# A change to a kernel

A Trainium2 kernel in raw Bass. Each change is traced through the code before it is run; then its result is given, and at the end why.

## The kernel

This version passes the check below. Parts that the changes do not touch are left out, as marked.

~~~python
import math
from contextlib import ExitStack
import concourse.bass as bass
from concourse import mybir
F32 = mybir.dt.float32
BF16 = mybir.dt.bfloat16
F16 = mybir.dt.float16
I32 = mybir.dt.int32
I16 = mybir.dt.int16
ALU = mybir.AluOpType
ACT = mybir.ActivationFunctionType
AX = mybir.AxisListType
P = 128
GT = 5
GE = GT * P
CG = 4
CT = CG * GT
W = 32
WT = 6
CP = CT * WT
WC = 96
R = 3
WN = 3
TS = 80
SPARES = 16
EPS = 1e-5
NOWHERE = 20000.0
DB = 9
def gnn_kernel(nc, x, src, dst, edge_attr, w_gcn, b_gcn, gamma, beta, u, w1, b1, w2, b2, w3, b3, out):
# ... lines 30 to 32 left out
    BC = NC // P
    NB = -(-N // P)
    CHUNKS = -(-NB // BC)
    FB = N // P
    TAILN = N - FB * P
    S = -(-E // (R * CT * P))
    STEPS = S
    GB = S * CG
    CC = R * S
# ... lines 42 to 44 left out
    KEYS = NB * WN
    MAIN = TS * (STEPS - 1)
    TILES = MAIN + SPARES
    MC = -(-MAIN // P)
    GC = -(-N // (WN * P))
# ... lines 50 to 63 left out
    with ExitStack() as ctx:
        def sb(name, shape, dt=F32, scope=ctx):
            return scope.enter_context(nc.sbuf_tensor(name, shape, dt))
        def bank(name, shape, scope):
            return scope.enter_context(nc.psum_tensor(name, shape, F32))
        def sem(name, scope):
            return scope.enter_context(nc.semaphore(name))
# ... lines 71 to 77 left out
        src_copied = sem("src_copied", ctx)
# ... lines 79 to 85 stand in the diff
        slot_now = sb("slot_now", [P, R, S])
# ... lines 87 to 91 left out
        iota_c = sb("iota_c", [P, WC])
        iota_w = sb("iota_w", [P, W])
# ... lines 94 to 127 left out
        before = sb("before", [P, GC + 1])
# ... lines 129 to 141 left out
        groups_below, ones_16, ident_16, ident_part, ident_far = (
# ... lines 143 to 150 stand in the diff
            link(v.scalar_tensor_tensor(out=size[:, 0:1], in0=size[:, 0:1], scalar=math.sqrt(N) * 1.01,
# ... lines 152 to 162 left out
        def choose_spares(v, link, spare_shift, spare_hot, chosen):
            whole = [P, GC, SPARES]
# ... lines 165 to 208 left out
        def turn_spares(pe, ps_keys, ps_lows, keyed, turned_back):
            pe.wait_ge(keyed, 1)
            pe.transpose(ps_keys[:, 0:SPARES], spare_keys[:], ident[0:SPARES, 0:SPARES])
            pe.transpose(ps_lows[:, 0:SPARES], spare_lows[:], ident[0:SPARES, 0:SPARES]).then_inc(turned_back, 1)
        def save_spares(v, ps_keys, ps_lows, turned_back):
# ... lines 214 to 219 stand in the diff
        HOTS = 4
        iota_deg = sb("iota_deg", [P, WT, CT], I16, degree)
# ... lines 222 to 231 left out
        hot_ready, counted, low_made, placed_deg, deg_step = (
            sem(f"deg_{n}", degree) for n in "hot counted low_made placed step".split())
        BATCHES = CC // DB
        def make_hot(v, b):
# ... lines 236 to 242 stand in the diff
            link(v.tensor_copy(node_int[:, 0, :], deg_node[:]))
# ... lines 244 to 247 left out
        def make_low(v, r):
            whole = [CP, P, S]
            return v.tensor_tensor(low_hot[r][:], node_low[:, r * S:(r + 1) * S].unsqueeze(1).to_broadcast(whole),
                                   iota_node[:], ALU.is_equal)
        def make_blocks(v, r):
            whole = [CP, NB, S]
            return v.tensor_tensor(block_hot[:, r], node_block[:, r * S:(r + 1) * S].unsqueeze(1).to_broadcast(whole),
                                   iota_node[:, 0:NB, :], ALU.is_equal)
        def weigh_blocks(v, r):
            whole = [CP, NB, S]
# ... lines 258 to 276 left out
        with ExitStack() as scope:
# ... lines 278 to 350 left out
            with nc.Block() as block:
# ... lines 352 to 380 left out
                def _(pool):
# ... lines 382 to 408 left out
                    for r in range(R):
                        whole = [GB, WT, CG, GT]
# ... lines 411 to 440 left out
                    for c in BY_POOL:
                        for k in range(width(c)):
                            n = c * BC + k
# ... lines 444 to 449 stand in the diff
                    pool.memset(acc[:, 1, NB * P:], 0.0)
                    pool.wait_ge(consts, CONSTS)
                @block.vector
                def _(v):
# ... lines 454 to 562 left out
                    for c in range(8, CHUNKS):
                        ins = bn_part(c)
                    link(ins)
                    v.bn_aggr(bn[:, 0:2], bstats[:].rearrange("p c k -> p (c k)")).then_inc(bn_ok, 1)
                    begin_pass(v, link)
                    v.wait_ge(placed_deg, CC)
                    v.tensor_tensor(dinv[:], dinv[:], ps_x[:, 0:NB], ALU.add)
                @block.scalar
                def _(act):
                    def save_turn(k):
                        act.wait_ge(turned, k + 1)
                        if k < R:
                            act.copy(drel[:, k * GB:(k + 1) * GB].rearrange("p g t -> p t g"), turn[k % 2][:, 0:GT, 0:GB])\
                               .then_inc(turn_read, 1)
                        else:
                            act.copy(rel[:, k - R], turn[k % 2][:, 0:GT, 0:GB]).then_inc(turn_read, 1)
# ... lines 579 to 708 left out
                        def _(v):
                            for s in (hot_ready, counted, low_made, placed_deg, deg_step):
                                v.sem_clear(s)
                            v.tensor_scalar(iota_deg[:], iota_deg[:], float(WT), None, ALU.add)
                            v.tensor_scalar(deg_node[:], deg_node[:], float(WT), None, ALU.add)
                    with nc.Block() as block:
                        @block.vector
                        def _(v):
                            link = chained(v, deg_step)
                            low_nodes(v, link)
                            for b in range(BATCHES):
                                make_hot(v, b)
                            for r in range(R):
                                make_low(v, r)
                                ins = make_blocks(v, r)
                            link(ins)
                            weigh_degrees(v, link, ps_tally)
                            v.wait_ge(placed_deg, CC)
                            v.tensor_tensor(dinv[:], dinv[:], ps_degree[:, 0:NB], ALU.add)
# ... lines 728 to 749 left out
        attr = sb("attr", [P, R * CG, GE])
        w1_sb = sb("w1_sb", [P, 3, P])
        w2_sb, w3_sb, b3_rows = (sb(n, [P, P]) for n in ("w2_sb", "w3_sb", "b3_rows"))
        attr_in = [sem(f"attr_in{k}", ctx) for k in range(R)]
        mlp_in, x_loaded = sem("mlp_in", ctx), sem("x_loaded", ctx)
# ... lines 755 to 765 left out
        ROWS = 3
        KB = 4
# ... lines 768 to 789 left out
        def normalize_chunk(act, c):
            for k in range(width(c)):
                n = c * BC + k
# ... lines 793 to 809 stand in the diff
            whole = [P, OCT // 2, P, 2]
            v.tensor_tensor(lo_hot[:, held],
                            src_lo[:, tiles].rearrange("p (b c) -> p b c", c=2).unsqueeze(2).to_broadcast(whole),
                            iota_lo[:].unsqueeze(1).to_broadcast(whole), ALU.is_equal)
            whole = [P, OCT // 2, KEYS, 2]
# ... lines 815 to 829 stand in the diff
# ... lines 830 to 840 left out
            ps_rows = [bank(f"ps_rows{k}", [P, BC, P], scope) for k in range(ROWS)]
            ps_self = [bank(f"ps_self{k}", [P, NC], scope) for k in range(2)]
            ps_plan = bank("ps_plan", [P, 512], scope)
            ps_keys, ps_lows = (bank(n, [P, KB * P], scope) for n in ("ps_keys", "ps_lows"))
# ... lines 845 to 876 left out
            with nc.Block() as block:
                @block.gpsimd
                def _(pool):
                    def gather_sources(k):
                        if k == 0:
                            pool.wait_ge(begins_ok, 1)
                            pool.wait_ge(src_copied, 48)
                        pool.indirect_dma_start(src_raw[:, k, :], None, src_elements,
                                                bass.IndirectOffsetOnAxis(ap=begin_int[:, k:k + 1], axis=0))\
                            .then_inc(src_in[k // KB], 16)
                    pool.wait_ge(affine, 1)
                    for c in range(SCALED_AHEAD):
                        scale(pool, c)
                    for k in range(MC):
# ... lines 891 to 896 stand in the diff
# ... lines 897 to 900 left out
                        if c >= ROWS:
                            pe.wait_ge(low_ready, c - ROWS + 1)
# ... lines 903 to 906 left out
                    def turn_self(c):
                        pe.wait_ge(low_ready, c + 1)
# ... lines 909 to 943 left out
                    for c in range(CHUNKS + 2):
# ... lines 945 to 951 left out
                        if c == 5:
                            pe.wait_ge(column_saved, 1)
# ... lines 954 to 960 stand in the diff
                        if c == 10:
                            turn_keys(1)
                        if c == 11:
                            turn_bases(pe, plan_base, spares_bounded, spares_based)
# ... lines 965 to 970 stand in the diff
# ... lines 971 to 984 left out
                    def save_low(b):
# ... lines 986 to 988 left out
                        act.copy(low_16[:, b % 2, 0:held(b), :], low_int[:, b % 2, 0:held(b), :]).then_inc(lows_ok, 1)
                    def save_keys(b):
# ... lines 991 to 993 left out
                        act.copy(key[:, part], key_bank(b)[:, 0:n])
                        act.copy(src_lo[:, part], low_bank(b)[:, 0:n]).then_inc(keys_saved, 1)
                    for c in range(CHUNKS + 2):
# ... lines 997 to 1002 stand in the diff
# ... lines 1003 to 1011 left out
# ... lines 1012 to 1017 stand in the diff
# ... lines 1018 to 1081 left out
                    for c in range(CHUNKS):
# ... lines 1083 to 1105 left out
                        if c == 9:
                            bound_spares(v, link, plan_spare, spares_summed, spares_bounded)
                        if c == 11:
                            save_bases(v, plan_base, spares_based)
                        if c == 12:
                            split_sources(2)
                    split_sources(3)
                    v.wait_ge(keys_saved, 1)
                    hot_of_tiles(v, 0, 0)
                    split_sources(4)
# ... lines 1116 to 1132 stand in the diff
        OCTS = TS // OCT
        QUADS = TS // QUAD
# ... lines 1135 to 1137 left out
        SUM_AT, SHORT_SUM_AT, LATE_SUM_AT = 24, 10, 56
        PLACE_AT, SHORT_PLACE_AT, LATE_PLACE_AT = 40, 15, 72
        PARTS = 2 * NB
        SHORT = 17
        LATE = SHORT + 1
        SHORT_PART = [range(PARTS * j // (SPARES - LAG), PARTS * (j + 1) // (SPARES - LAG)) for j in range(SPARES - LAG)]
        QUICK = 40
        QUICK_PART = [range(PARTS * j // QUICK, PARTS * (j + 1) // QUICK) for j in range(QUICK)]
# ... lines 1146 to 1151 stand in the diff
        def octs_before(s):
            return OCTS * s if s <= SHORT else OCTS * (s - 1) + SPARES // OCT
        def first_tile(s):
            return MAIN if s == SHORT else TS * (s - (s > SHORT))
        with ExitStack() as scope:
            counts_sb = [sb(f"counts_sb{k}", [P, NB, SLOTS], F16, scope) for k in range(2)]
            place_hot = sb("place_hot", [P, R, WC], scope=scope)
            sums_sb = sb("sums_sb", [P, R, P], scope=scope)
# ... lines 1160 to 1162 left out
            ps_sums = bank("ps_sums", [P, 512], scope)
            ps_place = bank("ps_place", [P, 512], scope)
            (pass_step, built, saved, multiplied, taken, summed, sums_saved, place_hots, placed, added,
             last_in, spare_added) = (sem(n, scope) for n in (
                "pass_step built saved multiplied taken summed sums_saved place_hots placed added "
                "last_in spare_added").split())
            (spares_chosen, spares_summed, spares_bounded, spares_based, spare_in, spares_keyed, spares_turned) = (
                sem(f"pass_{n}", scope) for n in (
                "spares_chosen spares_summed spares_bounded spares_based spare_in spares_keyed spares_turned").split())
            (x_lead, lead_step, lead_turned, lead_relu_ok, lead_added, lead_pooled, lead_var_ok, lead_root_ok, lead_norm_ok) = (
                sem(f"lead_{n}", scope) for n in "x step turned relu_ok added pooled var_ok root_ok norm_ok".split())
# ... lines 1174 to 1178 left out
            with nc.Fori(0, passes) as slot_pass:
                with nc.If(slot_pass > 0):
# ... lines 1181 to 1197 stand in the diff
                            pool.dma_reset()
                            for s in (attr_hots, sums_saved, place_hots, placed, added,
                                      spare_added, spares_bounded, spare_in):
                                pool.sem_clear(s)
                        @block.vector
                        def _(v):
# ... lines 1204 to 1209 stand in the diff
                        @block.tensor
                        def _(pe):
                            sum_spares(pe, pass_bank[0], pass_scratch[1], spares_chosen, spares_summed)
# ... lines 1213 to 1218 stand in the diff
                            v.tensor_scalar(iota_w[:], iota_w[:], float(W), None, ALU.add)
                            v.memset(key[:, 0:MAIN], NOWHERE)
                            v.tensor_scalar(slot_node[:], slot_node[:], float(W), None, ALU.add)
                            link(v.tensor_scalar(before[:], before[:], -float(SPARES), None, ALU.add))
                            begin_pass(v, link)
                            choose_spares(v, link, *pass_scratch, spares_chosen)
                            bound_spares(v, link, pass_bank[0], spares_summed, spares_bounded)
                            save_bases(v, pass_bank[1], spares_based)
# ... lines 1227 to 1232 stand in the diff
                            @block.sync
# ... lines 1234 to 1241 stand in the diff
                                    pe.sem_clear(s)
                            @block.scalar
                            def _(act):
                                for s in (multiplied, lead_turned, lead_var_ok, lead_norm_ok):
                                    act.sem_clear(s)
                            @block.gpsimd
                            def _(pool):
                                pool.dma_reset()
                                for s in (attr_hots, sums_saved, place_hots, placed, added,
                                          spare_added):
                                    pool.sem_clear(s)
                            @block.vector
                            def _(v):
                                for s in (pass_step, lead_step, lead_pooled, lead_root_ok):
                                    v.sem_clear(s)
                                link = chained(v, pass_step)
                                v.memset(key[:], NOWHERE)
                                v.tensor_scalar(slot_now[:], slot_now[:], -float(WC), None, ALU.add)
                                link(v.tensor_scalar(starts[:], starts[:], float(WC), None, ALU.add))
                                v.tensor_scalar(starts_int[:], starts[:], float(N), None, ALU.min)
                        with nc.Block() as block:
                            @block.vector
                            def _(v):
                                first_hots_of_pass(v)
# ... lines 1266 to 1287 stand in the diff
                        @block.gpsimd
                        def _(pool):
                            for n in range(PLACES):
# ... lines 1291 to 1297 stand in the diff
                                pool.wait_ge(lead_relu_ok, c + 1)
                                pool.tensor_tensor(chunk(x_again, c), chunk(x_again, c), lead_relu[:, c * NC:(c + 1) * NC],
                                                   ALU.add).then_inc(lead_pooled, 1)
                        @block.scalar
                        def _(act):
                            def save_quad(s, k):
                                n = quads_before(s) + k
                                act.wait_ge(built, n + 1)
                                if k == 0 and s >= 2:
                                    act.wait_ge(multiplied, s - 1)
# ... lines 1308 to 1311 left out
                            def save_sums(s):
                                act.wait_ge(summed, R * (s + 1))
                                if s >= 1:
# ... lines 1315 to 1323 stand in the diff
                            for c in range(LEAD):
                                act.wait_ge(lead_turned, c + 1)
# ... lines 1326 to 1330 left out
                            act.wait_ge(lead_var_ok, 1)
                            take_root(act, GROUPS[0], lead_root_ok)
                            act.wait_ge(lead_norm_ok, 1)
# ... lines 1334 to 1336 left out
                        def _(v):
                            regs = [[v.alloc_register(f"start{k}_{j}") for j in range(R)] for k in range(2)]
                            base_regs = [v.alloc_register(f"base{j}") for j in range(SPARE_ADDS)]
                            def make_oct(s, b):
                                n = octs_before(s) + b
                                if n >= HELD:
                                    v.wait_ge(built, OCT // QUAD * (n - HELD + 1))
                                first = first_tile(s) + b * OCT
                                hot_of_tiles(v, n % HELD, first)
                            def make_attr_hot(a):
# ... lines 1347 to 1353 stand in the diff
                                    v.wait_ge(spare_added, min(SPARES, (s + 1 - LATE) * SPARE_ADDS))
# ... lines 1355 to 1360 left out
                            def take_spares():
                                v.wait_ge(multiplied, SHORT + 1)
                                v.wait_ge(taken, SHORT)
# ... lines 1364 to 1375 left out
                            def add_spares(s):
                                first = (s - LATE - 1) * SPARE_ADDS
                                v.wait_ge(taken, s - 1)
                                v.load(base_regs, base_int[0:1, first:first + SPARE_ADDS])
                                for j in range(SPARE_ADDS):
                                    if first + j >= 1:
                                        v.wait_ge(spare_added, first + j)
                                    start = v.snap(base_regs[j], min_val=0, max_val=N)
                                    win = acc[:, 0, bass.ds(start, WN)]
# ... lines 1385 to 1391 stand in the diff
                            for s in range(STEPS):
                                load_starts(s)
                                if s == SHORT:
                                    make_oct(s, 0)
# ... lines 1396 to 1415 stand in the diff
                                    if 0 < s - LATE <= SPARES // SPARE_ADDS and b == 5:
# ... lines 1417 to 1420 left out
                            v.wait_ge(x_lead, 16 * LEAD)
# ... lines 1422 to 1436 left out
                        def _(pe):
                            def build_tile(quads, octs, q, first, offset, tiles=TS):
# ... lines 1439 to 1443 left out
                                if q % OCT == OCT - 2 and q + 2 < tiles:
                                    pe.wait_ge(hots, octs + q // OCT + 2)
# ... lines 1446 to 1450 left out
                            def multiply(side, parts, tiles=TS):
                                product = ps_product[side][:, 0:tiles * WN].rearrange("p (n t) -> p n t", n=WN)
                                counts = counts_sb[side][:].rearrange("p h (n t) -> p h n t", n=WN)[:, :, :, 0:tiles]
                                for part in parts:
                                    h, low = divmod(part, 2)
                                    ins = pe.matmul(ps_product[side][:, 0:SLOTS] if tiles == TS else product, table_sb[:, h, low, :],
                                                    counts_sb[side][:, h, :] if tiles == TS else counts[:, h], start=(part == 0),
# ... lines 1458 to 1472 stand in the diff
                                if before == 2:
                                    pe.wait_ge(attr_in[1], s * 16 + 16)
                                if before == 1:
# ... lines 1476 to 1506 stand in the diff
                                    elif q >= LAG and not first:
# ... lines 1508 to 1517 stand in the diff
                                    build_tile(quads_before(s), octs_before(s), q, False, octs_before(s), SPARES)
                                    if q < LAG:
                                        multiply(side, PART[TS - LAG + q])
                                    if q == SHORT_SUM_AT - 1:
                                        pe.wait_ge(attr_hots, s * R + R)
                                    if q == LAG:
                                        pe.wait_ge(taken, s - 2)
                                    ready_to_sum(s, False, SHORT_SUM_AT - q)
                                    ready_to_place(s, False, SHORT_PLACE_AT - q)
# ... lines 1527 to 1535 stand in the diff
                            with pe.Fori(2, (SHORT + 1) // 2) as i:
                                step(i, 1, 3)
                                step(i, 0, 4)
                            short_step()
# ... lines 1540 to 1548 stand in the diff
                            pe.wait_ge(saved, quads_before(s))
                            pe.wait_ge(taken, s - 2)
                            pe.wait_ge(spare_added, SPARES)
                            for c in range(LEAD):
# ... lines 1553 to 1555 left out
                                ins.then_inc(lead_turned, 1)
# ... lines 1557 to 1582 left out
                def _(sp):
                    sp.wait_ge(zeroed, 1)
                    sp.dma_start(xs[0:TAILN, FB, :], x[FB * P:N, :]).then_inc(tail_in, 16)
                    for c in range(CHUNKS):
                        sp.wait_ge(y_ready, c + 1)
                        rows_of = y_ring[:, c % 2, :].rearrange("p (b f) -> p b f", b=BC)
                        if c < CHUNKS - 1:
                            sp.dma_start(out_full[:, c * BC:(c + 1) * BC, :], rows_of).then_inc(y_out[c % 2], 16)
                        else:
                            sp.dma_start(out[FB * P:FB * P + TAIL_EVEN, :], rows_of[0:TAIL_EVEN, 0, :])\
                              .then_inc(y_out[c % 2], 16)
                            sp.dma_start(out[FB * P + TAIL_EVEN:N, :], rows_of[TAIL_EVEN:TAILN, 0, :])\
                              .then_inc(last_out, 16)
                    for k in range(2):
                        sp.wait_ge(y_out[k], 16 * ((CHUNKS - k + 1) // 2))
                    sp.wait_ge(last_out, 16)
# ... lines 1599 to 1764 left out
~~~

## The check

Each version is built for the chip and then run in the instruction-level simulator with its race detector on. The run must end, and the outputs must be finite and agree with the reference within bounds. A version can fail by a data race, a semaphore race, a deadlock, NaN or inf, wrong values, a read of memory that it has not written, or a refusal by the build. The simulator fills memory that was never written with NaN and refuses most reads of bytes that still belong to an earlier tile. The race detector takes semaphore waits and drains, with what follows from them, as order. Queue order serves between TensorE's matmuls and transposes, except in the row-tile case below; on another engine it does not order a compute instruction's write after an earlier compute instruction's read, whatever the distance. It also counts as data races, when nothing orders them, two engines on one PSUM bank and 32-partition quadrant, reads included; two matmuls from different row tiles of one tiling mode into one bank and quadrant; and two Pool instructions in which different Q7 cores both read or both write the same 16 partitions, the cores being counted from each operand's start partition. A wait on an engine's compute instruction covers its earlier compute instructions. Most reads of SBUF or PSUM bytes last written under another tensor's name are refused, padding included.

## Change 1, to the kernel above

~~~diff
--- before.py
+++ after.py
@@ -79,7 +79,8 @@
         dinv = sb("dinv", [P, NB])
         acc = sb("acc", [P, 2, AW])
         rel = sb("rel", [P, R, GT, GB], I16)
-        drel = sb("drel", [P, R * GB, GT], I16)
+        drel_flat = sb("drel", [P, R * GB * GT], I16)
+        drel = drel_flat[:].rearrange("p (g t) -> p g t", t=GT)
         src_lo = sb("src_lo", [P, TILES], F16)
         key = sb("key", [P, TILES], F16)
         slot_node = sb("slot_node", [P, R, S])
@@ -143,8 +144,6 @@
             sb(n, [P, P], F16) for n in ("groups_below", "ones_16", "ident_16", "ident_part", "ident_far"))
         FAR = 1000.0
         SPLIT = 11
-        def flat(tile):
-            return tile[:].rearrange("p g t -> p (g t)")
         def find_scale(v, link):
             v.scalar_tensor_tensor(out=size[:, 0:1], in0=GAMMA, scalar=-1.0, in1=GAMMA, op0=ALU.mult, op1=ALU.max)
             link(v.scalar_tensor_tensor(out=size[:, 1:2], in0=BETA, scalar=-1.0, in1=BETA, op0=ALU.mult, op1=ALU.max))
@@ -214,6 +213,25 @@
             v.wait_ge(turned_back, 1)
             v.tensor_copy(key[:, MAIN:TILES], ps_keys[:, 0:SPARES])
             v.tensor_copy(src_lo[:, MAIN:TILES], ps_lows[:, 0:SPARES])
+        EARLY = 2
+        LATER = STEPS - EARLY
+        attr_hot = sb("attr_hot", [P, R, GT, CG, W])
+        early_hots, early_summed, early_saved = (sem(n, ctx) for n in ("early_hots", "early_summed", "early_saved"))
+        early_in = [sem(f"early_in{r}", ctx) for r in range(R)]
+        early_sums = drel_flat[:, 0:2 * EARLY * R * P].bitcast(F32)\
+            .rearrange("p (e j f) -> p e j f", e=EARLY, j=R)
+        def set_of_place(s):
+            return s + EARLY if s < LATER else s - LATER
+        def hot_of_attr(engine, s, r, made):
+            whole = [P, GT, CG, W]
+            engine.tensor_tensor(attr_hot[:, r], rel[:, r, :, s * CG:(s + 1) * CG].unsqueeze(3).to_broadcast(whole),
+                                 iota_w[:].unsqueeze(1).unsqueeze(1).to_broadcast(whole), ALU.is_equal)\
+                  .then_inc(made, 1)
+        def early_hot(engine, e):
+            for r in range(R):
+                if e >= 1:
+                    engine.wait_ge(early_summed, (e - 1) * R + r + 1)
+                hot_of_attr(engine, e, r, early_hots)
         h_t = acc[:, 0, 0:NB * P]
         xs = acc[:, 1, 0:NB * P].rearrange("p (b f) -> p b f", f=P)
         degree = ExitStack()
@@ -236,7 +254,7 @@
             if b >= HOTS:
                 v.wait_ge(counted, DB * (b - HOTS + 1))
             whole = [P, DB, WT, CT]
-            offsets = flat(drel)[:, b * DB * CT:(b + 1) * DB * CT].rearrange("p (c k) -> p c k", k=CT)
+            offsets = drel_flat[:, b * DB * CT:(b + 1) * DB * CT].rearrange("p (c k) -> p c k", k=CT)
             v.tensor_tensor(hot[b % HOTS][:], offsets.unsqueeze(2).to_broadcast(whole),
                             iota_deg[:].unsqueeze(1).to_broadcast(whole), ALU.is_equal).then_inc(hot_ready, 1)
         def low_nodes(v, link):
@@ -444,6 +462,8 @@
                             ins = pool.tensor_scalar(h_of(c, k), xs[:, n, :], rstd[:, n:n + 1],
                                                      shift[:, n:n + 1], ALU.mult, ALU.add)
                         ins.then_inc(h_by_pool, 1)
+                    pool.wait_ge(turn_read, 2 * R)
+                    early_hot(pool, 0)
                     for c in range(CHUNKS):
                         h_is_ready(pool, c)
                         pool.memset(acc[:, 1, c * NC:c * NC + width(c) * P], 0.0)
@@ -793,17 +813,38 @@
                 ins = act.activation(h2_ring[:, c % 2, k * P:(k + 1) * P], x_again[:, n, :], ACT.Relu,
                                      scale=rstd[:, n:n + 1], bias=shift[:, n:n + 1])
             return ins
-        def load_attr(sp, a, groups):
+        def load_attr(sp, a, groups, landed):
             c, r = divmod(a, R)
             first = (r * GB + c * CG) * GE
             sp.dma_start(attr[:, r * CG:r * CG + groups, :],
                          edge_attr[first:first + groups * GE, :].rearrange("(g p t) f -> p g (t f)", p=P, t=GT))\
-              .then_inc(attr_in[r], 16)
+              .then_inc(landed[r], 16)
+        def load_early(sp):
+            for e in range(1, EARLY):
+                for r in range(R):
+                    sp.wait_ge(early_summed, (e - 1) * R + r + 1)
+                    load_attr(sp, e * R + r, CG, early_in)
+            for r in range(R):
+                sp.wait_ge(early_summed, (EARLY - 1) * R + r + 1)
+                load_attr(sp, EARLY * R + r, CG, attr_in)
+        def sum_set(pe, sums, j, summed_up):
+            for t in range(GT):
+                for g in range(CG):
+                    ins = pe.matmul(sums[g * W:(g + 1) * W, j * P:(j + 1) * P], attr_hot[:, j, t, g, :],
+                                    attr[:, j * CG + g, t * P:(t + 1) * P], start=(t == 0), stop=(t == GT - 1))
+            ins.then_inc(summed_up, 1)
+        def sum_early(pe, e, sums):
+            for j in range(R):
+                pe.wait_ge(early_hots, e * R + j + 1)
+                pe.wait_ge(early_in[j], 16 * (e + 1))
+                sum_set(pe, sums, j, early_summed)
+        def save_early(act, e, sums):
+            act.wait_ge(early_summed, (e + 1) * R)
+            act.copy(early_sums[:, e].rearrange("p j f -> p (j f)"), sums[:, 0:R * P]).then_inc(early_saved, 1)
         OCT = 8
         HELD = 4
         lo_hot = sb("lo_hot", [P, HELD, OCT // 2, P, 2], BF16)
         key_hot = sb("key_hot", [P, HELD, OCT // 2, KEYS, 2], BF16)
-        attr_hot = sb("attr_hot", [P, R, GT, CG, W])
         hots, attr_hots = sem("hots", ctx), sem("attr_hots", ctx)
         def hot_of_tiles(v, held, first):
             tiles = slice(first, first + OCT)
@@ -815,15 +856,9 @@
             v.tensor_tensor(key_hot[:, held],
                             key[:, tiles].rearrange("p (b c) -> p b c", c=2).unsqueeze(2).to_broadcast(whole),
                             iota_key[:].unsqueeze(1).to_broadcast(whole), ALU.is_equal).then_inc(hots, 1)
-        def hot_of_attr(v, s, r):
-            whole = [P, GT, CG, W]
-            v.tensor_tensor(attr_hot[:, r], rel[:, r, :, s * CG:(s + 1) * CG].unsqueeze(3).to_broadcast(whole),
-                            iota_w[:].unsqueeze(1).unsqueeze(1).to_broadcast(whole), ALU.is_equal).then_inc(attr_hots, 1)
         def first_hots_of_pass(v):
             for b in range(HELD):
                 hot_of_tiles(v, b, b * OCT)
-            for r in range(R):
-                hot_of_attr(v, 0, r)
         KEY_BATCHES = -(-MC // KB)
         with ExitStack() as scope:
             spare_shift, spare_hot = (sb(n, [P, GC, SPARES], scope=scope) for n in ("spare_shift", "spare_hot"))
@@ -891,6 +926,7 @@
                         gather_sources(k)
                     gather_spares(pool, spares_bounded, spare_in)
                     pool.memset(acc[:, 0, NB * P:], 0.0)
+                    early_hot(pool, 1)
                 @block.tensor
                 def _(pe):
                     def turn_rows(c):
@@ -954,7 +990,10 @@
                             pe.matmul(plan_before, groups_below[:], over_16[:], start=True, stop=False)
                             pe.matmul(plan_before, of_column[:], upto_one[:], start=False, stop=True)\
                               .then_inc(before_ready, 1)
+                        if c == 5:
+                            sum_early(pe, 0, ps_lows)
                         if c == 7:
+                            pe.wait_ge(early_saved, 1)
                             turn_keys(0)
                         if c == 8:
                             sum_spares(pe, plan_spare, spare_hot[:], spares_chosen, spares_summed)
@@ -965,6 +1004,8 @@
                     for b in range(2, KEY_BATCHES):
                         turn_keys(b)
                     turn_spares(pe, spare_keys_at, spare_lows_at, spares_keyed, spares_turned)
+                    pe.wait_ge(low_ready, CHUNKS)
+                    sum_early(pe, 1, ps_rows[0][:].rearrange("p b f -> p (b f)"))
                 @block.scalar
                 def _(act):
                     act.wait_ge(kept, 1)
@@ -997,6 +1038,7 @@
                         if c < CHUNKS:
                             save_high(c)
                         if c == 6:
+                            save_early(act, 0, ps_lows)
                             save_low(0)
                         if c >= 2:
                             save_self(c - 2)
@@ -1012,6 +1054,7 @@
                     save_low(4)
                     save_keys(3)
                     save_keys(4)
+                    save_early(act, 1, ps_rows[0][:].rearrange("p b f -> p (b f)"))
                 @block.vector
                 def _(v):
                     link = chained(v, bn_link)
@@ -1116,17 +1159,16 @@
                     key_spares(v, link, spare_in, spares_keyed)
                     for b in range(1, HELD):
                         hot_of_tiles(v, b, b * OCT)
-                    for r in range(R):
-                        hot_of_attr(v, 0, r)
                     save_spares(v, spare_keys_at, spare_lows_at, spares_turned)
                 @block.sync
                 def _(sp):
                     for a in range(R):
-                        load_attr(sp, a, CG)
+                        load_attr(sp, a, CG, early_in)
                     sp.dma_start(w1_sb[:], w1.rearrange("(k p) n -> p k n", p=P)).then_inc(mlp_in, 16)
                     sp.dma_start(w2_sb[:], w2).then_inc(mlp_in, 16)
                     sp.dma_start(w3_sb[:], w3).then_inc(mlp_in, 16)
                     sp.dma_start(b3_rows[:], b3.rearrange("(a n) -> a n", a=1).to_broadcast([P, P])).then_inc(mlp_in, 16)
+                    load_early(sp)
         more = nc.values_load(more_int[0:1, 0:1], min_val=0, max_val=N * W)
         passes = nc.snap(more // (W * WT) + 1)
         QUAD = 4
@@ -1146,6 +1188,7 @@
         SPARE_ADDS = 4
         PLACES = R * S
         assert SLOTS <= 512 and R * WC <= 512 and R * P <= 512 and TS % (2 * OCT) == 0 and SPARES == 2 * OCT and HELD == 4 and OCTS % HELD == 2
+        assert EARLY == 2 and LATER % 2
         assert STEPS % 2 and SHORT % 2 and SHORT + 1 + SPARES // SPARE_ADDS < STEPS
         def quads_before(s):
             return QUADS * s if s <= SHORT else QUADS * (s - 1) + SPARES // QUAD
@@ -1181,17 +1224,16 @@
                     with nc.Block() as block:
                         @block.sync
                         def _(sp):
-                            for s in (summed, last_in, x_lead, x_loaded, *attr_in):
+                            for s in (summed, last_in, x_lead, x_loaded, *attr_in, *early_in):
                                 sp.sem_clear(s)
-                            for a in range(R):
-                                load_attr(sp, a, CG)
                         @block.tensor
                         def _(pe):
                             for s in (hots, built, saved, taken, spares_chosen, spares_keyed, lead_relu_ok, lead_added):
                                 pe.sem_clear(s)
                         @block.scalar
                         def _(act):
-                            for s in (multiplied, spares_summed, spares_based, spares_turned, lead_turned, lead_var_ok, lead_norm_ok):
+                            for s in (multiplied, spares_summed, spares_based, spares_turned, lead_turned, lead_var_ok, lead_norm_ok,
+                                      early_hots, early_summed, early_saved):
                                 act.sem_clear(s)
                         @block.gpsimd
                         def _(pool):
@@ -1204,6 +1246,15 @@
                             for s in (pass_step, lead_step, lead_pooled, lead_root_ok):
                                 v.sem_clear(s)
                     with nc.Block() as block:
+                        @block.sync
+                        def _(sp):
+                            for a in range(R):
+                                load_attr(sp, a, CG, early_in)
+                            load_early(sp)
+                        @block.scalar
+                        def _(act):
+                            for e in range(EARLY):
+                                save_early(act, e, ps_sums)
                         @block.gpsimd
                         def _(pool):
                             gather_spares(pool, spares_bounded, spare_in)
@@ -1213,6 +1264,10 @@
                             turn_bases(pe, pass_bank[1], spares_bounded, spares_based)
                             pe.wait_ge(spares_keyed, 1)
                             turn_spares(pe, pass_bank[0], pass_bank[1][:, 512:], spares_keyed, spares_turned)
+                            for e in range(EARLY):
+                                if e >= 1:
+                                    pe.wait_ge(early_saved, e)
+                                sum_early(pe, e, ps_sums)
                         @block.vector
                         def _(v):
                             link = chained(v, pass_step)
@@ -1227,6 +1282,8 @@
                             key_spares(v, link, spare_in, spares_keyed)
                             save_spares(v, pass_bank[0], pass_bank[1][:, 512:], spares_turned)
                             first_hots_of_pass(v)
+                            for e in range(EARLY):
+                                early_hot(v, e)
                 with nc.Fori(0, chunk_passes) as chunk_pass:
                     with nc.If(chunk_pass > 0):
                         with nc.Block() as block:
@@ -1234,8 +1291,8 @@
                             def _(sp):
                                 for s in (summed, last_in, x_lead, x_loaded, *attr_in):
                                     sp.sem_clear(s)
-                                for a in range(R):
-                                    load_attr(sp, a, CG)
+                                for r in range(R):
+                                    load_attr(sp, EARLY * R + r, CG, attr_in)
                             @block.tensor
                             def _(pe):
                                 for s in (hots, built, saved, taken, lead_relu_ok, lead_added):
@@ -1266,22 +1323,22 @@
                     with nc.Block() as block:
                         @block.sync
                         def _(sp):
-                            for a in range(R, CC):
+                            for a in range((EARLY + 1) * R, CC):
                                 c, r = divmod(a, R)
-                                sp.wait_ge(summed, a - R + 1)
+                                sp.wait_ge(summed, a - (EARLY + 1) * R + 1)
                                 groups = min(CG, FULL - r * GB - c * CG)
                                 for g in range(groups, CG):
                                     sp.dma_start(attr[:, r * CG + g, :], attr_last).then_inc(last_in, 16)
                                 if groups < CG:
                                     sp.wait_ge(last_in, 16 * (CG - groups))
-                                load_attr(sp, a, groups)
+                                load_attr(sp, a, groups, attr_in)
                             def load_rows(c, loaded):
                                 sp.dma_start(x_again[:, c * BC:(c + 1) * BC, :], x_full[:, c * BC:(c + 1) * BC, :])\
                                   .then_inc(loaded, 16)
-                            sp.wait_ge(summed, CC - R + 1)
+                            sp.wait_ge(summed, LATER * R - R + 1)
                             for c in range(LEAD):
                                 load_rows(c, x_lead)
-                            sp.wait_ge(summed, CC)
+                            sp.wait_ge(summed, LATER * R)
                             for c in range(LEAD, CHUNKS - 1):
                                 load_rows(c, x_loaded)
                             sp.wait_ge(x_loaded, 16 * (CHUNKS - 1 - LEAD))
@@ -1291,7 +1348,7 @@
                                 s, kind = divmod(n, R)
                                 if n >= R:
                                     pool.wait_ge(placed, n - R + 1)
-                                pool.tensor_scalar(place_hot[:, n % R, :], iota_c[:], slot_now[:, kind, s:s + 1], None,
+                                pool.tensor_scalar(place_hot[:, n % R, :], iota_c[:], slot_now[:, kind, set_of_place(s):set_of_place(s) + 1], None,
                                                    ALU.is_equal).then_inc(place_hots, 1)
                             pool.wait_ge(x_lead, 16 * LEAD)
                             for c in range(LEAD // 2, LEAD):
@@ -1315,9 +1372,9 @@
                                     act.wait_ge(placed, R * s)
                                 act.copy(sums_sb[:].rearrange("p j f -> p (j f)"), ps_sums[:, 0:R * P]).then_inc(sums_saved, 1)
                             for s in range(STEPS):
-                                sum_at = SHORT_SUM_AT if s == SHORT else LATE_SUM_AT if s > SHORT else SUM_AT
+                                sum_at = SHORT_SUM_AT if s == SHORT else LATE_SUM_AT if s > SHORT or s == 0 else SUM_AT
                                 for k in range(SPARES // QUAD if s == SHORT else QUADS):
-                                    if k == sum_at // QUAD:
+                                    if k == sum_at // QUAD and s < LATER:
                                         save_sums(s)
                                     save_quad(s, k)
                             act.wait_ge(multiplied, STEPS - 1)
@@ -1347,7 +1404,7 @@
                                 s, r = divmod(a, R)
                                 if a >= R:
                                     v.wait_ge(summed, a - R + 1)
-                                hot_of_attr(v, s, r)
+                                hot_of_attr(v, s + EARLY, r, attr_hots)
                             def take_product(s):
                                 v.wait_ge(multiplied, s + 1)
                                 if s >= LATE:
@@ -1385,7 +1442,7 @@
                                     v.tensor_tensor(win, win, spare_sums[:, first + j, :], ALU.add)\
                                      .then_inc(spare_added, 1)
                             def load_starts(s):
-                                v.load(regs[s % 2], starts_int[0:1, s, :])
+                                v.load(regs[s % 2], starts_int[0:1, set_of_place(s), :])
                             def make_attr_hots(s):
                                 for r in range(R):
                                     make_attr_hot(R * s + r)
@@ -1396,20 +1453,23 @@
                                     make_oct(s, 1)
                                     take_product(s - 2)
                                     continue
-                                sum_at, place_at = ((LATE_SUM_AT, LATE_PLACE_AT) if s > SHORT else (SUM_AT, PLACE_AT))
+                                sum_at, place_at = ((LATE_SUM_AT, LATE_PLACE_AT) if s > SHORT or s == 0 else
+                                                    (SUM_AT, PLACE_AT))
                                 for b in range(HELD if s == 0 else 0, OCTS):
                                     make_oct(s, b)
+                                    if s == 0 and b < HELD + R:
+                                        make_attr_hot(b - HELD)
                                     if s == LATE and b == 2:
                                         make_attr_hots(s)
                                     if s == LATE and b == 3:
                                         add(SHORT)
                                     if s >= 2 and s != LATE + 1 and b == 3:
                                         take_product(s - 2)
-                                    if s < STEPS - 1 and b == min(sum_at // OCT + 2, OCTS - 1):
+                                    if s + 1 < LATER and b == min(sum_at // OCT + 2, OCTS - 1):
                                         make_attr_hots(s + 1)
-                                    if s < SHORT and b == place_at // OCT + 3:
+                                    if 0 < s < SHORT and b == place_at // OCT + 3:
                                         add(s)
-                                    if s > LATE and b == 1:
+                                    if (s > LATE or s == 1) and b == 1:
                                         add(s - 1)
                                     if s == LATE and b == 9:
                                         take_spares()
@@ -1458,15 +1518,9 @@
                                                     stop=(part == 2 * NB - 1))
                                 if parts[-1] == 2 * NB - 1:
                                     ins.then_inc(multiplied, 1)
-                            def sum_attr(s):
+                            def sum_attr():
                                 for j in range(R):
-                                    for t in range(GT):
-                                        for g in range(CG):
-                                            ins = pe.matmul(ps_sums[g * W:(g + 1) * W, j * P:(j + 1) * P],
-                                                            attr_hot[:, j, t, g, :],
-                                                            attr[:, j * CG + g, t * P:(t + 1) * P],
-                                                            start=(t == 0), stop=(t == GT - 1))
-                                    ins.then_inc(summed, 1)
+                                    sum_set(pe, ps_sums, j, summed)
                             def ready_to_sum(s, first, before):
                                 if before == 3:
                                     pe.wait_ge(attr_in[0], s * 16 + 16)
@@ -1476,31 +1530,33 @@
                                     pe.wait_ge(attr_in[2], s * 16 + 16)
                                 if before == 0 and not first:
                                     pe.wait_ge(sums_saved, s)
-                            def ready_to_place(s, first, before):
+                            def ready_to_place(s, first, before, early=False):
                                 if before == 3:
                                     pe.wait_ge(place_hots, s * R + R)
                                 if before == 2 and not first:
                                     pe.wait_ge(added, s * R)
-                                if before == 1:
+                                if before == 1 and not early:
                                     pe.wait_ge(sums_saved, s + 1)
-                            def place(s):
+                            def place(sums):
                                 for j in range(R):
-                                    pe.matmul(ps_place[:, j * WC:(j + 1) * WC], sums_sb[:, j, :], place_hot[:, j, :],
+                                    pe.matmul(ps_place[:, j * WC:(j + 1) * WC], sums[:, j, :], place_hot[:, j, :],
                                               start=True, stop=True).then_inc(placed, 1)
                             def step(i, odd, like):
                                 s, first = i * 2 - odd, like == 0
                                 side = odd
                                 quads = s * QUADS - (QUADS - SPARES // QUAD if like >= 5 else 0)
                                 octs = s * OCTS - (OCTS - SPARES // OCT if like >= 5 else 0)
-                                sum_at, place_at = (LATE_SUM_AT, LATE_PLACE_AT) if like >= 5 else (SUM_AT, PLACE_AT)
+                                sum_at, place_at = (LATE_SUM_AT, LATE_PLACE_AT) if like >= 5 or first else (SUM_AT, PLACE_AT)
+                                early = like == 8
                                 for q in range(TS):
-                                    if q == sum_at - 1:
+                                    if q == sum_at - 1 and not early:
                                         pe.wait_ge(attr_hots, s * R + R)
                                     build_tile(quads, octs, q, first, OCTS * odd)
                                     if q == LAG and like >= 3:
                                         pe.wait_ge(taken, s - 2)
-                                    ready_to_sum(s, first, sum_at - q)
-                                    ready_to_place(s, first, place_at - q)
+                                    if not early:
+                                        ready_to_sum(s, first, sum_at - q)
+                                    ready_to_place(s, first, place_at - q, early)
                                     if like == 5:
                                         if LAG <= q < LAG + QUICK:
                                             multiply(1 - side, QUICK_PART[q - LAG], SPARES)
@@ -1508,10 +1564,10 @@
                                         multiply(1 - side, PART[q - LAG])
                                     if q < LAG and like >= 2 and like not in (5, 6):
                                         multiply(side, PART[TS - LAG + q])
-                                    if q == sum_at:
-                                        sum_attr(s)
+                                    if q == sum_at and not early:
+                                        sum_attr()
                                     if q == place_at:
-                                        place(s)
+                                        place(early_sums[:, s - LATER] if early else sums_sb)
                             def short_step():
                                 s, side = SHORT, SHORT % 2
                                 for q in range(SPARES):
@@ -1527,9 +1583,9 @@
                                     if q >= LAG:
                                         multiply(1 - side, SHORT_PART[q - LAG])
                                     if q == SHORT_SUM_AT:
-                                        sum_attr(s)
+                                        sum_attr()
                                     if q == SHORT_PLACE_AT:
-                                        place(s)
+                                        place(sums_sb)
                             assert PART[0][0] == 0
                             for s in range(3):
                                 step((s + 1) // 2, s % 2, s)
@@ -1540,9 +1596,11 @@
                             step(LATE // 2, 0, 5)
                             step(LATE // 2 + 1, 1, 6)
                             step(LATE // 2 + 1, 0, 7)
-                            with pe.Fori(LATE // 2 + 2, (STEPS + 1) // 2) as i:
+                            with pe.Fori(LATE // 2 + 2, (LATER + 1) // 2) as i:
                                 step(i, 1, 7)
                                 step(i, 0, 7)
+                            step((LATER + 1) // 2, 1, 8)
+                            step((LATER + 1) // 2, 0, 8)
                             s, side = STEPS, STEPS % 2
                             for q in range(LAG):
                                 multiply(side, PART[TS - LAG + q])
~~~

### Trace

1. The diff, in order.
 - `drel` becomes a view of the flat I16 `drel_flat`; `flat` goes.
 - `attr_hot` moves ahead of `degree`. New are `early_hots`, `early_summed`, `early_saved`, `early_in[3]`, `early_sums` (F32 over drel bytes), `set_of_place` and helpers.
 - `make_hot` reads `drel_flat`.
 - Pool makes early hots 0 in the first block and hots 1 in the plan block.
 - `load_attr` takes its semaphore; `load_early`, `sum_set`, `sum_early`, `save_early` are new.
 - PE sums set 0 into `ps_lows` and set 1 into `ps_rows[0]`; ACT saves both.
 - Slot passes clear the new semaphores and redo early sums through `ps_sums`; chunk passes reload set 2.
 - The main loop sums sets 2 onward in steps 0 to LATER-1, and places sets 0 and 1 in the last two steps. Step 0 takes the late positions.

2. Sizes. `save_keys(4)` is the last of `KEY_BATCHES`, so MC is 17 to 20 and 80(S-1) > 2048, giving S >= 27. `early_sums` needs 2*2*3*128 = 1536 I16; `drel_flat` has 3*4*S*5 = 60S, at least 1620. It fits. The slice starts at element 0 and is contiguous, so 1536 I16 becomes 768 F32 = 2*3*128. LATER is S-2 with S odd, so the assert holds. Take S = 27, LATER = 25.

3. Could ACT overwrite drel while it is still wanted? Its printed readers are `make_hot`, in the degree work. `save_early` runs in a later block, and slot passes rebuild no degrees. Reads go through `early_sums`, a view of the same tensor, so the name is unchanged. The `act.copy` into `drel[...]` sees the same address order as before.

4. Space: `attr_hot` is 3*5*4*32*4 = 7680 bytes per partition. It now also stands beside the degree tensors. The sizes of those are left out, so the total cannot be formed.

5. Pool hot 0: `pool.wait_ge(turn_read, 2 * R)`. `save_turn` increments once per k, k = 0..5, with rel written at 3, 4, 5. Six covers all rel copies. Is `iota_w` ready before `pool.wait_ge(consts, CONSTS)`, which comes later? Its writer is left out. ACT's last copy waits for PE's turn, and a wait on an engine's compute instruction covers its earlier compute instructions, so a constant that its engine made before its own signal of that kind into that chain is covered. The printed lines do not settle it further. Operands are SBUF only, which Pool may read; the pattern has three free dims 5, 4, 32.

6. Set 0. PE at c == 5 waits `early_hots` 1, 2, 3 and `early_in[j]` 16, and writes columns 0 to 383 of `ps_lows`. The g index selects quadrants, so each `start` clears only its own quadrant's bits, after the previous j is complete; its data stays, as the Trainium skill's PSUM page says of `first_mm`. ACT at c == 6 waits `early_summed` 3, copies, and raises `early_saved`. PE waits `early_saved` 1 before `turn_keys(0)`, the first printed turn of keys. Can ACT and PE lock? ACT's c = 6 needs `turn_rows(6)` and PE's c = 5 sums, which need only Pool's old hots and DMA. It closes.

7. Set 1. Pool's `early_hot(pool, 1)` waits `early_summed` 1, 2, 3 per r before it rewrites `attr_hot[:, r]`. SP waits the same values before reloading attr, into `early_in`, reaching 32. PE waits hots 4, 5, 6 and `early_in` 32. Only one load per semaphore is in flight, because the second follows PE's wait for the first. Pool reaches it after `gather_spares`, which needs DVE's `spares_bounded` at c == 9; nothing there waits on set 1.

8. Is `ps_rows[0]` free? PE waits `low_ready` CHUNKS, the semaphore that `turn_rows` uses for reuse of these banks (c - ROWS + 1). With NC/128 blocks it must hold 384 columns; `ps_self` is two of [P, NC] beside six other banks, all eight used, which fits NC = 512. Where `spare_keys_at` and `key_bank` stand is left out. ACT's save waits `early_summed` 6, after PE's last write to it.

9. Set 2: SP waits `early_summed` 4, 5, 6, then loads a = 6, 7, 8 into `attr_in`. In the main block PE step 0 waits `attr_in` 16, which is set 2. SP's a = 9 waits `summed` 1, a = 11 waits 3, the last a = 80 waits 73 = 24*3+1. Each r part is overwritten only after its step's sum. Total per semaphore is 25*16, and PE's last wait at s = 24 is 400. Clears at the next pass therefore meet no outstanding increment.

10. Step 0 on DVE: octs 4, 5, 6 are followed by attr hots 0, 1, 2 of set 2, with no wait as a < R; PE's earlier reads are behind a block end. PE waits `attr_hots` 3 at q = 55. At q = 54 it wants 8 hots octs. `make_oct(0, 9)` needs built 12, 48 tiles, which PE passes without summing. At b = 9 `make_attr_hots(1)` waits `summed` 1 to 3, given at q = 56; PE then needs at q = 70 ten octs, which are already made. No cycle.

11. ACT saves sums 0 at k = 14, before quad 14, waiting `summed` 3; quads 0 to 13 cover tiles 0 to 55. PE places at q = 72 after `sums_saved` 1. DVE's `add(0)` now falls at s = 1, b = 1, using regs[0], while `load_starts(1)` filled regs[1]. PE step 1 waits `added` 3 at q = 38. `add(1)` follows at b = 8, as place_at//8+3. Each step is added once.

12. Middle and end: s = 16 makes hots 17 at b = 5; s = 17 continues; s = 18 makes 18 at b = 2 and 19 at b = 9; s = 23 makes 24; s = 24 makes none. PE runs 18, 19, 20, then Fori(11, 13) gives 21 to 24, then steps 25 and 26 with like 8. `early_sums[:, s - LATER]` is 0 and 1; `set_of_place(25)` is 0 and (26) is 1, in both Pool's `slot_now` and DVE's `starts_int`. For s < 25 all use s + 2, matching `hot_of_attr(v, s + EARLY, ...)`. Early placing still waits `place_hots` and `added`; only `sums_saved` is skipped, and ACT saves only for s < 25.

13. x_again: loads wait `summed` 73 and 75, where step 24 is now the last attr use. That keeps the old relation to the final set. No attr load follows, and SP issues a = 78 to 80 before these waits; PE's sum of them needs `attr_in`, so they have landed.

14. Slot pass: ACT clears the three early semaphores, SP clears `early_in`, then a block boundary. DVE updates `iota_w`, and makes early hots after its linked work; set 1's hots wait `early_summed`. PE waits `early_saved` 1 before reusing `ps_sums`. ACT writes `early_sums` while no place reads it. A chunk pass changes slot and start offsets and `key`, on which the stored sums do not depend, so they stay valid; it reloads set 2 after clearing `attr_in`. No stale hots matter, as step 0 remakes them.

15. Weighing: every traced count closes. The riskiest new access is PE's write of set 1 into `ps_rows[0]`, closed by `pe.wait_ge(low_ready, CHUNKS)`. What remains are the unseen writer of `iota_w`, the place of the spare banks, and the space beside the degree tensors. None is a fault on the printed lines, so the forecast is that the version passes.

Verdict before the run: it passes the check (chance of passing: 77 in 100).

### Result

The version was refused by the build.

~~~text
AssertionError: tensor_tensor on nc.gpsimd: is_equal with in0 dt.int16, in1 dt.float32 and out dt.float32 has no Pool-engine datapath: with a floating-point out the Pool engine runs only pow, or add, subtract and mult on floating-point inputs (neuron-cc: NCC_IBIR766 "the Pool engine only supports pow/add/subtract/mult for float TensorTensor", or NCC_IXCG966 / NCC_IXCG083 when in0 is a 32- or 64-bit integer); use nc.vector.tensor_tensor
  line 398, in gnn_kernel: @block.gpsimd
  line 466, in _: early_hot(pool, 0)
  line 234, in early_hot: hot_of_attr(engine, e, r, early_hots)
  line 227, in hot_of_attr: engine.tensor_tensor(attr_hot[:, r], rel[:, r, :, s * CG:(s + 1) * CG].unsqueeze(3).to_broadcast(whole),
~~~

## Trying a fix

The build refuses the first early hot. Pool's `early_hot(pool, 0)` reaches `hot_of_attr`, a `tensor_tensor` with `ALU.is_equal`, int16 `rel` as in0, float32 `iota_w` as in1 and float32 `attr_hot` as output. By the message, with a floating-point output Pool's `tensor_tensor` runs only pow, or add, subtract and mult on floating-point inputs. Before the change this same compare ran on `v`. The slip is the engine, and `early_hot(pool, 1)` in the plan block repeats it. A repair can make both sets on the Vector engine, without a cycle. Set 0 fits at the start of the plan block, where a block end already orders `rel` and `iota_w`. Set 1 fits after `save_spares`: PE raises `early_summed` 1 to 3 at c == 5, and `turn_spares` comes before PE's wait for the set 1 hots.

~~~diff
--- before.py
+++ after.py
@@ -463,6 +463,4 @@
                                                      shift[:, n:n + 1], ALU.mult, ALU.add)
                         ins.then_inc(h_by_pool, 1)
-                    pool.wait_ge(turn_read, 2 * R)
-                    early_hot(pool, 0)
                     for c in range(CHUNKS):
                         h_is_ready(pool, c)
@@ -927,5 +925,4 @@
                     gather_spares(pool, spares_bounded, spare_in)
                     pool.memset(acc[:, 0, NB * P:], 0.0)
-                    early_hot(pool, 1)
                 @block.tensor
                 def _(pe):
@@ -1058,4 +1055,5 @@
                 @block.vector
                 def _(v):
+                    early_hot(v, 0)
                     link = chained(v, bn_link)
                     v.tensor_copy(degs_int[:, 0, 0:NB], dinv[:]).then_inc(kept, 1)
@@ -1161,4 +1159,5 @@
                         hot_of_tiles(v, b, b * OCT)
                     save_spares(v, spare_keys_at, spare_lows_at, spares_turned)
+                    early_hot(v, 1)
                 @block.sync
                 def _(sp):
~~~

Both sets now use the engine that ran this compare before. Counts stay 3 and 6 on `early_hots`; set 0 waits for nothing, and set 1 waits only for sums PE finishes before its key turns. PE's set 1 sums also follow the Vector reads in `save_spares`. Still open, since the build stopped early, is whether ACT's last key copies share `ps_rows[0]`. A pass is more likely than not. Chance of passing: 72 in 100.

The patched version passed the check.

The pass confirms that both sets of early hots may be made on the Vector engine at the chosen places; the patched version was not run on a chip. The patch cures the fault. It gives up Pool's share: set 0 no longer overlaps the first block, and set 1 now waits behind `save_spares`. Neither placement was tested alone. That a block end orders `iota_w` rests on its left-out writer.

## Why change 1 failed

The rule comes from the message: a Pool `tensor_tensor` is legal or not by its ALU operation together with its operand dtypes, and an equality compare with a floating-point output falls outside what it allows. Before the change the helper was called only with the Vector engine's `v`, so the compare never reached Pool; the change passes `pool` to it. The build stops there, so the simulator and its race detector examined nothing of this version.

On a chip. The build refuses this version, so no program exists and nothing reaches a chip.

The trace in hindsight. Step 5 went wrong. It closed the legality of the new Pool instruction with "Operands are SBUF only, which Pool may read; the pattern has three free dims 5, 4, 32", and so checked memory and shape but neither the operation nor the dtypes. All were printed: `rel` is created with `I16`, `iota_w` and `attr_hot` take `dt=F32`, and the helper holds `ALU.is_equal`. The printed kernel gave a warning: its one printed Pool `tensor_tensor` uses `ALU.add`, and the Pool compare for `place_hot` is a `tensor_scalar`, a different instruction. The Trainium skill's GPSIMD page advises the Vector engine for elementwise work, a reason to look twice at the move.

Step 15 ranked `ps_rows[0]` as the riskiest access and left out the engine move. Its "None is a fault on the printed lines" covers only the points it lists, and its forecast of a pass is false: the refused instruction stands in the printed lines. Step 7 took Pool's hots for set 1 as sound and looked only at their waits; the patched version makes them on the Vector engine. Step 9 also miscounts one wait, without bearing on the refusal: by `a - (EARLY + 1) * R + 1`, SP's a = 80 waits `summed` 80 - 9 + 1 = 72, not 73, which is still the end of the sum that reads the part being overwritten.

To carry over. When a helper takes the engine as a parameter and a change moves `tensor_tensor` from the Vector engine to Pool, check the ALU operation together with every operand's dtype, not only memory and shape: with a floating-point output, Pool's `tensor_tensor` has no `is_equal`.
